# A change to a kernel

A Trainium2 kernel in Tile. Each change is traced through the code before it is run; then its result is given, and at the end why.

## The inputs

From the reference program:

~~~python
kernel_name = 'mk_gnn_resnorm_d1_gnn_r8_d3ed68'
~~~

The reference program's inputs, by name, type and shape:

~~~text
x: float32 [12500, 256]
src: int32 [212500]
dst: int32 [212500]
L0_gnn_W_gc: float32 [256, 256]
L0_gnn_b_gc: float32 [256]
L0_gnn_W_res: float32 [256, 256]
L0_gnn_b_res: float32 [256]
L0_gnn_Wg: float32 [256, 64]
L0_gnn_bg: float32 [64]
L0_gnn_w1: float32 [64, 256, 512]
L0_gnn_b1: float32 [64, 512]
L0_gnn_w2: float32 [64, 512, 256]
L0_gnn_b2: float32 [64, 256]
L0_gnn_gamma: float32 [256]
L0_gnn_beta: float32 [256]
~~~

## The kernel

This version passes the check below. Parts that the changes do not touch are left out, as marked.

~~~python
import heapq
from contextlib import ExitStack
import concourse.bass as bass
import concourse.tile as tile
from concourse import mybir
from concourse._compat import with_exitstack
F32 = mybir.dt.float32
F16 = mybir.dt.float16
BF16 = mybir.dt.bfloat16
I32 = mybir.dt.int32
U32 = mybir.dt.uint32
AF = mybir.ActivationFunctionType
# ... lines 13 to 16 left out
P = 128
N = 12500
D = 256
H = 512
E = 64
CAP = 1024
EPS = 1e-5
M = 212500
NT = (N + P - 1) // P
NP = NT * P
# ... lines 27 to 34 left out
SW = 78
SEG = -(-EC // SW)
RK = 8
GR = 12
# ... lines 39 to 44 left out
MC = UG * GR
SKIP = L - GR * P
BITS = SKIP.bit_length()
LAST = M - HE - (NL - 1) * L
assert LAST <= GR * P
ROWS = MC - (GR - -(-LAST // P))
# ... lines 51 to 53 left out
NPW = 2 * NP // PW
# ... lines 55 to 59 left out
ET = 56
NOWHERE = 2 * NP
# ... lines 62 to 76 left out
TU = 16
TA = 52
NA = TA * P
ZR = NP - NA
TOKENS_A = [
# ... lines 82 to 91 left out
SIZES_B = [TOKENS_B[r] for r in ORDER_B]
MOST_A = TOKENS_A[0] * TU
assert MOST_A <= 4 * P
WIDE = 3
RPE = CAP // P
NSLOT = E * RPE
WROW = 2 * H + 4 * D + 4
OUTSIDE = 1000000.0
GROUPS = [(t, 7) for t in range(0, 91, 7)] + [(91, 6)]
# ... lines 101 to 105 left out
def pieces_of(sizes, most):
    parts = []
    for i, size in enumerate(sizes):
        tiles = -(-size * TU // P)
        k = -(-tiles // most)
        b = 0
        for j in range(k):
            m = (tiles - b + k - j - 1) // (k - j)
            parts.append((i, b, min(m * P, size * TU - b * P)))
            b += m
    return parts
# ... lines 117 to 134 left out
):
    nc = tc.nc
    V, S, T, GP = nc.vector, nc.scalar, nc.tensor, nc.gpsimd
# ... lines 138 to 141 left out
    dram = ctx.enter_context(tc.tile_pool(name="dram", bufs=1, space=DRAM))
    const = ctx.enter_context(tc.tile_pool(name="const", bufs=1))
# ... lines 144 to 146 left out
    xw_d = dram.tile([ZR, DL], F32, name="xw_d")
    oa_d = dram.tile([sum(TOKENS_A) * TU, D], F32, name="oa_d")
    og_d = dram.tile([E * CAP + P, D], F32, name="og_d")
    acc_d = dram.tile([1 + NPW, P, PW], F32, name="acc_d")
    z_d = dram.tile([2 * ZR + E * CAP, D], F32, name="z_d")
# ... lines 152 to 163 left out
    route = ctx.enter_context(tc.tile_pool(name="route", bufs=1))
    total = route.tile([P, E], F32)
    tables = route.tile([P, 2, 2, NSLOT], I32)
    snd = route.tile([P, NSLOT], BF16)
    total_a = route.tile([P, E], F32)
    slot_a = route.tile([P, NSLOT], I32)
# ... lines 170 to 177 left out
    slot, sorted_ = tables[:, 0], tables[:, 1]
    flat = tables.rearrange("p a b c -> p (a b c)")
    accp = ctx.enter_context(tc.tile_pool(name="acc", bufs=1))
    acc = accp.tile([P, 2 * NP], F32)
    acc2 = acc.rearrange("p (h n) -> p h n", h=2)
    xs = acc.rearrange("p (t d) -> p t d", d=D)
    edge_stack = ctx.enter_context(ExitStack())
    edge = edge_stack.enter_context(tc.tile_pool(name="edge", bufs=1))
# ... lines 186 to 199 left out
    def hot(o, v2, n, g, lane_b):
        p = v2.shape[0]
        V.tensor_tensor(
# ... lines 203 to 207 left out
            op=ALU.is_equal,
# ... lines 209 to 222 left out
        of = [(y[s * up : s * up + r, :n], slice(s * n, (s + 1) * n)) for s in range(sides)]
# ... lines 224 to 228 left out
    ps2 = sums.enter_context(tc.tile_pool(name="s_ps2", bufs=2, space=PSUM))
    ps1 = sums.enter_context(tc.tile_pool(name="s_ps1", bufs=1, space=PSUM))
    inner = sums.enter_context(ExitStack())
    one = inner.enter_context(tc.tile_pool(name="s_one", bufs=1))
    hp = inner.enter_context(tc.tile_pool(name="s_hot", bufs=5))
    sp2 = inner.enter_context(tc.tile_pool(name="s_out", bufs=2))
    tab = ps1.tile([P, NSLOT], F32, name="tab")
# ... lines 236 to 246 left out
    line = line_stack.enter_context(tc.tile_pool(name="line", bufs=1))
# ... lines 248 to 256 left out
    def piece(i, n=1):
        return acc[:, i * PW : (i + n) * PW]
# ... lines 259 to 262 left out
    def scrap_of(n):
# ... lines 264 to 266 left out
        assert scrap_at <= MC
        return v
    def scrap_f(n):
# ... lines 270 to 272 left out
        assert scrap_r_at <= MC
# ... lines 274 to 302 left out
    GP.iota(
        lane_b, pattern=[[1, P]], base=0, channel_multiplier=0,
        allow_small_or_imprecise_dtypes=True,
    )
    diff = const.tile([P, P], I32)
    GP.iota(diff, pattern=[[1, P]], base=0, channel_multiplier=-1)
    place = const.tile([P, SW], F32)
    GP.iota(
        place, pattern=[[1, SW]], base=1, channel_multiplier=0,
        allow_small_or_imprecise_dtypes=True,
    )
    part_i = const.tile([P, 1], I32)
    GP.iota(part_i, pattern=[[1, 1]], base=0, channel_multiplier=1)
    slots = const.tile([P, NSLOT], F16)
    GP.iota(
        slots, pattern=[[1, NSLOT]], base=0, channel_multiplier=0,
        allow_small_or_imprecise_dtypes=True,
    )
    a = 0
    for b in sorted(set(TOKENS_A), reverse=True):
        n = TOKENS_A.count(b)
        GP.iota(
            from_a[:, a : a + n], pattern=[[b * TU, n]], base=sum(TOKENS_A[:a]) * TU,
            channel_multiplier=0, allow_small_or_imprecise_dtypes=True,
        )
        a += n
    for k, sizes in enumerate((TOKENS_A, TOKENS_B)):
        for b in set(sizes):
            a, n = sizes.index(b), sizes.count(b)
            GP.memset(room[:, k, a : a + n], float(b * TU))
    GP.iota(cen[:, :HG], pattern=[[H_STEP, HG]], base=0, channel_multiplier=0)
    GP.iota(cen[:, HG:], pattern=[[L_STEP, NL]], base=L_FROM << 8, channel_multiplier=0)
    idents = const.tile([P, 2 * P], F32)
    ident = idents[:, :P]
    V.tensor_scalar(ident, diff, 0.0, None, op0=ALU.is_equal)
    V.tensor_copy(idents[:, P:], ident)
    ident_b = scrap_of(64).bitcast(BF16)
    V.tensor_scalar(ident_b, diff, 0.0, None, op0=ALU.is_equal)
# ... lines 341 to 344 left out
    before = const.tile([P, P], BF16)
    V.tensor_scalar(before, diff, 0.0, None, op0=ALU.is_gt)
# ... lines 347 to 357 left out
    V.tensor_scalar(steps, diff, 1.0, -0.5, op0=ALU.is_equal, op1=ALU.mult)
    V.scalar_tensor_tensor(steps, ident, 0.5, steps, op0=ALU.mult, op1=ALU.add)
    wrap = const.tile([P, P], F32)
    V.tensor_scalar(wrap, diff, float(1 - P), 0.5, op0=ALU.is_equal, op1=ALU.mult)
# ... lines 362 to 364 left out
    GP.memset(zero, 0.0)
# ... lines 366 to 373 left out
    second = [(t, n) for t, n in GROUPS if t >= ET] + [(NT - 1, 1)]
# ... lines 375 to 380 left out
    for k, to in enumerate((src_col, rel)):
# ... lines 382 to 388 left out
    GP.iota(
        place.rearrange("p (s c) -> p s c", c=SW), pattern=[[0, SEG], [1, SW]], base=1,
        channel_multiplier=0, allow_small_or_imprecise_dtypes=True,
# ... lines 392 to 398 left out
    assert len(lent_rows) == EX and EX % RR == 0
# ... lines 400 to 408 left out
    def first_row(c):
        GP.indirect_dma_start(
# ... lines 411 to 433 left out
    V.scalar_tensor_tensor(key, dst_t, float(P), place, op0=ALU.mult, op1=ALU.add)
# ... lines 435 to 437 left out
    V.tensor_tensor(key, key, ends, op=ALU.mult)
# ... lines 439 to 468 left out
    V.tensor_single_scalar(some_i, top_i, 14, op=ALU.arith_shift_right)
# ... lines 470 to 498 left out
    V.tensor_single_scalar(cen, cen, 8, op=ALU.arith_shift_right)
    V.tensor_scalar(lim[:, 0], cen, float(-SL), 0.0, op0=ALU.add, op1=ALU.max)
    V.tensor_scalar_min(lim[:, 0], lim[:, 0], float(N - W))
    V.tensor_scalar(lim[:, 1], cen, float(SL), float(N - W), op0=ALU.add, op1=ALU.min)
# ... lines 503 to 541 left out
    def found(v):
        for j in range(4):
            c = 4 * v + j
            V.scalar_tensor_tensor(
                hit, lane[:, :NT], hi[:, c : c + 1], looked[(v + 1) % 2][:, j],
                op0=ALU.is_equal, op1=ALU.mult, accum_out=fac[:, c : c + 1],
# ... lines 548 to 574 left out
    def check_windows():
        junk = raw[:, 2 * EC + EC // 2 : 2 * EC + EC // 2 + HC]
        for k, (lim_of, op) in enumerate(((0.0, ALU.is_lt), (float(W), ALU.is_ge))):
# ... lines 578 to 599 left out
    def lend(n, dt, of=None):
# ... lines 601 to 604 left out
    o_his = [lend(G * NT // 2, BF16).rearrange("p (k c) -> p k c", c=NT) for _ in range(2)]
    o_los = [lend(GD * P // 2, BF16).rearrange("p (k c) -> p k c", c=P) for _ in range(2)]
    assert spot <= 3 * PW
    l_out = [late[:NL, k * GR * P : (k + 1) * GR * P] for k in range(2)]
    spot = 2 * GR * P
    s_los = [
        lend(GA * P // 2, BF16, late[:EP]).rearrange("p (k c) -> p k c", c=P) for _ in range(2)
    ]
    digs = [lend(CK * G, I32, late[:EP]) for _ in range(2)]
    hi2s = [lend(CK * G, BF16, late[:EP]).rearrange("p (k b) -> p k b", b=2) for _ in range(2)]
    lo2s = [
        lend(CK * GD, BF16, late[:EP]).rearrange("p (k g b) -> p k g b", g=GD, b=2)
        for _ in range(2)
    ]
    nbs = [lend(CK * GA, F32, late[:EP]).rearrange("p (k g) -> p k g", g=GA) for _ in range(2)]
# ... lines 620 to 624 left out
    assert spot <= 4 * PW
# ... lines 626 to 640 left out
    def marking():
        ops = []
        def each(f, a=0):
            for s, e in spans(a):
                ops.append(lambda s=s, e=e: f(s, e))
# ... lines 646 to 652 left out
        ops.append(first)
        ops.append(lambda: V.tensor_scalar(
            at_w, l_dst, n0_lane[:NL], 255.0, op0=ALU.subtract, op1=ALU.min
        ))
        each(lambda a, b: V.tensor_tensor(
            is_self[:, a:b], l_src[:, a:b], l_dst[:, a:b], op=ALU.is_equal
        ))
        each(lambda a, b: V.tensor_tensor(
            again[:, a:b], l_dst[:, a:b], l_dst[:, a - 1 : b - 1], op=ALU.is_equal
# ... lines 662 to 665 left out
        ops.append(lambda: V.scalar_tensor_tensor(
# ... lines 667 to 669 left out
        for i, (lim_of, op) in enumerate(((0.0, ALU.is_lt), (float(W), ALU.is_ge))):
            ops.append(lambda i=i, lim_of=lim_of, op=op: V.tensor_scalar(
# ... lines 672 to 680 left out
        def fit():
            V.tensor_scalar(
                fits[:, 1:2], fit_p, float(LAST - L), 0.0, op0=ALU.add, op1=ALU.is_gt
# ... lines 684 to 686 left out
        ops.append(fitting)
        ops.append(lambda: V.memset(is_self, 1.0))
        ops.append(lambda: V.tensor_tensor_scan(
            before_, is_self, left[:, :L], 0.0, op0=ALU.mult, op1=ALU.add
        ))
        ops.append(fit)
# ... lines 693 to 696 left out
        each(lambda a, b: V.scalar_tensor_tensor(
            l_buf[:, a:b], left[:, a + 1 : b + 1], float(MARK), at_w[:, a:b],
            op0=ALU.mult, op1=ALU.add,
        ))
        each(lambda a, b: V.scalar_tensor_tensor(
            l_w[:, a:b], l_w[:, a:b], float(2 * MARK), l_buf[:, a:b],
            op0=ALU.mult, op1=ALU.add,
        ))
        ops.append(lambda: V.tensor_scalar_min(l_b, before_, float(SKIP)))
# ... lines 706 to 709 left out
        ops.append(lambda: V.tensor_scalar_add(l_b, left[:, :L], -1.0))
# ... lines 711 to 715 left out
        by = 1 << bit
# ... lines 717 to 732 left out
    def lag_at(t):
        return min(LAG if t < CA else LAG_B, max(1, (ROWS - 10 - t) // 12))
    def at_row(c, f):
        heapq.heappush(todo, (c, len(given_at), f))
        given_at.append(c)
# ... lines 738 to 740 left out
    def take(name, t, f):
        queue[name].append(f)
        if len(queue[name]) == 1:
            later(t, f)
    def give(name, t, k=0.5):
        queue[name].pop(0)
# ... lines 747 to 755 left out
    turning, to_turn = [0], []
    def hold(t, f):
        to_turn.append(f)
        next_turn(t)
    def next_turn(t):
        while to_turn and turning[0] < 2:
            turning[0] += 1
            to_turn.pop(0)(t)
# ... lines 764 to 770 left out
    def one_hot(c):
        assert c < laid_to[0]
# ... lines 773 to 775 left out
        if c < NE:
            o_last[u] = V.tensor_scalar(
                o_of[u][:, j], lane, rel[:, c : c + 1], fac[:, c : c + 1],
                op0=ALU.is_equal, op1=ALU.mult,
            )
        else:
            o_last[u] = V.tensor_scalar(
                o_of[u][:, j], lane, rel[:, c : c + 1], None,
                op0=ALU.is_equal, op1=ALU.add, accum_out=o_sum[:, c % 16 : c % 16 + 1],
            )
    def row(c):
        g, j = divmod(c, GR)
        last = j == GR - 1 or c == ROWS - 1
        u, k = divmod(c, RR)
        h_row, turn_of = place_of(c)
        if c >= EA + EX:
            i = GP.indirect_dma_start(
# ... lines 793 to 797 left out
            if k == 0 and turn_of in row_last:
                sync(i, row_last.pop(turn_of))
# ... lines 800 to 809 left out
        if m == 0:
            sync(i, o_last.pop(v))
        if m == OR - 1:
            del o_of[v]
# ... lines 814 to 818 left out
    def own(g):
        if g < HG:
            return
        if (g - HG) % 4 == 0:
            n = min(4, UG - g)
            own_begins["from"] = g
            _, own_begins["n0"] = nc.values_load_multi_w_load_instructions(
# ... lines 826 to 833 left out
    def out_of(g, n, t):
# ... lines 835 to 837 left out
        p = p_of.pop(g)
# ... lines 839 to 844 left out
    def add_own(g, s, p, t):
        V.scalar_tensor_tensor(
            s[:, :D], own_of.pop(g), s[:, D:], p[:, :D], op0=ALU.mult, op1=ALU.add
# ... lines 848 to 855 left out
    begun, added, started, nodes_go = [0], [0], [-100], [False]
    BETWEEN = 12
    def to_nodes(g, q, t):
        if g % 4 == 0:
            n = min(4, UG - g)
            _, r = nc.values_load_multi_w_load_instructions(
# ... lines 862 to 878 left out
    def begin_nodes(t):
        ready = NT if added[0] == UG else first_node(added[0]) // P
        while begun[0] < NT:
            n = 2
            if begun[0] + n > ready:
                break
            between = max(6, min(BETWEEN, 2 * lag_at(t) + 2))
            at = max(t, started[0] + (3 * BETWEEN + 4 if begun[0] == TA else between))
            started[0] = at
            if at > t:
                at_row(at, lambda t, t0=begun[0], n=n: nodes(t0, n, t))
            else:
                nodes(begun[0], n, t)
            begun[0] += n
    xts = {}
    def fetch(t0):
# ... lines 895 to 897 left out
        xt = xts[t0] = two.tile([P, 2, DL], F32, name="xt", bufs=3)
        if t0 < TA:
            xt, of = xt[:, :, :D], x[t0 * P : t0 * P + (n - 1) * P + r]
        else:
            assert t0 in made and (t0 < NT - 2 or NT - 1 in made)
            of = xw_d[t0 * P - NA : t0 * P - NA + (n - 1) * P + r]
        S.dma_start(xt[:r, :n], of.rearrange("(t p) d -> p t d", p=r))
    made = set()
# ... lines 906 to 942 left out
    def nodes(t0, n, t):
        r = rows(t0)
        fetch(t0 + n)
        xt = xts.pop(t0)
        early = t0 < TA
        v = {}
        def of(name, shape, dt=F32, bufs=None):
            v[name] = two.tile(shape, dt, name=name, bufs=bufs or 3)
# ... lines 951 to 966 left out
        def turned(t):
            q = v.pop("q").rearrange("p (i k n) -> p i k n", i=2, k=2)
            S.copy(of("xT", [P, 2, 2, P], bufs=2)[:, :n, :, :r], q[:, :n, :, :r])
# ... lines 970 to 1005 left out
        def best(t):
# ... lines 1007 to 1024 left out
            for j in range(n):
                V.tensor_scalar(
                    o1[:r, j], lane_b[:r, :E], ix[:r, j, 0:1], None, op0=ALU.is_equal
                )
                V.scalar_tensor_tensor(
                    both[:r, j], lane_b[:r, :E], ix[:r, j, 1:2], o1[:r, j],
                    op0=ALU.is_equal, op1=ALU.add,
# ... lines 1032 to 1065 left out
        def ranks(t):
            for i in range(n):
# ... lines 1068 to 1072 left out
                for k in range(2):
                    V.scalar_tensor_tensor(
                        junk[:r], lane[:r, :E], v["ix"][:r, i, k : k + 1], ahead[:r],
                        op0=ALU.is_equal, op1=ALU.mult, accum_out=v["rk"][:r, i, k : k + 1],
# ... lines 1077 to 1084 left out
        def codes(t):
# ... lines 1086 to 1091 left out
            V.scalar_tensor_tensor(
                of("lo", [P, 2, 2])[:r, :n], blk[:r, :n], float(-P), rk[:r, :n],
# ... lines 1094 to 1096 left out
            V.tensor_scalar(
                code[:r, :n], blk[:r, :n], float(RPE), OUTSIDE, op0=ALU.is_ge, op1=ALU.mult
            )
            V.tensor_add(code[:r, :n], code[:r, :n], blk[:r, :n])
            V.scalar_tensor_tensor(
                code[:r, :n], ix[:r, :n], float(RPE), code[:r, :n], op0=ALU.mult, op1=ALU.add
# ... lines 1103 to 1109 left out
        def entries(i, k, t):
            at = two.tile([P, NSLOT], BF16, name="at", bufs=4)
            V.tensor_scalar(
                at[:r], slots[:r], v["code"][:r, i, k : k + 1], None, op0=ALU.is_equal
            )
            lo = v["lo"][:r, i, k : k + 1]
            vals = two.tile([P, 2, P], BF16, name="vals", bufs=4)
            V.tensor_scalar(
                vals[:r, 0], lane_b[:r], lo, float(P * (1 + t0 + i + k * NT)),
                op0=ALU.is_equal, op1=ALU.mult,
            )
            V.tensor_scalar(
                vals[:r, 1], lane_b[:r], lo, part[:r], op0=ALU.is_equal, op1=ALU.mult
            )
            later(t, lambda t: enter(i, k, at, vals, t))
        def enter(i, k, at, vals, t):
            for m in range(2):
                T.matmul(
                    tab, vals[:r, m], at[:r],
                    start=t0 + i in (0, TA) and k + m == 0,
                    stop=t0 + i in (TA - 1, NT - 1) and k + m == 2,
                )
            if t0 + i == TA - 1 and k == 1:
                at_row(t + 2, pass_a)
        (scale if early else begin)(t)
    at = 0
    def strip(n, k=1, dt=F32):
        nonlocal at
        v = []
        for _ in range(k):
            if at < NA < at + n:
                at = NP
            v.append((acc[:, at : at + n]).bitcast(dt))
            at += n
        assert at <= NP + NA
        return v
    h1_a = strip(4 * MOST_A, 2)
    xT_a = strip(2 * MOST_A, 2)
    (base_a,), (ix_at,), b1_a = strip(E), strip(8), strip(4, 2)
    w1_a, xg_a = strip(2 * H), strip(D2)
    w1_a, w2_a = w1_a + strip(2 * H), strip(4 * D, 2)
    bb_a = strip(D, 2)
    yo_a = strip(D, 3)
    (found_a,) = strip(8 * E)
    xg_a += strip(D2, 6)
    ix_at = ix_at.rearrange("p (k t) -> p k t", k=2)
# ... lines 1156 to 1162 stand in the diff
    def order_b():
        spot = 0
        def one(shape):
            nonlocal spot
            v = found_a[: shape[0], spot : spot + shape[1]]
            spot += shape[1]
            return v
        ord_p = hp_a[:1, : 2 * E].rearrange("p (k e) -> p k e", k=2)
        order_of(one, total, room[:, 1], ord_p, exp_b, over_b, True)
        V.tensor_add(over_n, over_a, over_b)
    def order_of(one, total, room, ord_p, exp, over, by_turns=False):
        junk, cnt, pos, perm = one([E, E]), one([E, 1]), one([E, 2]), one([E, E])
        V.scalar_tensor_tensor(
            junk, total[:E], 1.0, ident[:E, :E], op0=ALU.mult, op1=ALU.mult, accum_out=cnt
        )
        V.tensor_scalar(
            junk, total[:E], cnt, None, op0=ALU.is_gt, op1=ALU.add, accum_out=pos[:, 0:1]
        )
        V.scalar_tensor_tensor(
            junk, total[:E], cnt, below[:E], op0=ALU.is_equal, op1=ALU.mult,
            accum_out=pos[:, 1:2],
        )
        V.tensor_add(pos[:, 0:1], pos[:, 0:1], pos[:, 1:2])
        V.tensor_scalar(perm, lane[:E, :E], pos[:, 0:1], None, op0=ALU.is_equal)
        V.tensor_copy(pos[:, 0:1], part[:E])
        V.tensor_scalar_min(pos[:, 1:2], cnt, float(CAP))
        for k in range(2):
            T.matmul(ord_p[:, k], pos[:, k : k + 1], perm, start=True, stop=True)
        first, to = ord_p[:, 0], [exp[:, k] for k in range(2)]
        if by_turns:
            first = first.rearrange("p (h e) -> p e h", h=2)
            to = [v.rearrange("p (e h) -> p e h", h=2) for v in to]
        V.tensor_copy(to[0], first)
        V.tensor_scalar_mul(to[1], first, float(RPE))
        more = one([1, E])
# ... lines 1198 to 1205 stand in the diff
        V.tensor_scalar(slot_a, node, float(-P), 0.0, op0=ALU.add, op1=ALU.max)
        V.memset(dense_a, 0)
        spot = 0
        def one(shape):
            nonlocal spot
            v = w1_a[1][: shape[0], spot : spot + shape[1]]
            spot += shape[1]
            return v
        junk, cnt, perm = order_of(
            one, total_a, room[:, 0], hp_a[:1, : 2 * E].rearrange("p (k e) -> p k e", k=2),
            exp_a, over_a,
        )
        V.scalar_tensor_tensor(
            junk, perm, 1.0, from_a, op0=ALU.mult, op1=ALU.mult, accum_out=cnt
        )
        V.tensor_scalar_mul(junk, ident[:E, :E], cnt)
        base_p = hp_a[:, 2 * E : 3 * E]
        T.matmul(base_p, ones_f[:E], junk, start=True, stop=True)
        V.tensor_copy(base_a, base_p)
        def look_up(a):
            for k in range(2):
                for i in range(4):
                    V.scalar_tensor_tensor(
                        found_a[:, (4 * k + i) * E : (4 * k + i + 1) * E], lane[:, :E],
                        ix_a[:, k, a + i : a + i + 1], base_a,
                        op0=ALU.is_equal, op1=ALU.mult, accum_out=ix_at[:, k, i : i + 1],
                    )
            V.tensor_tensor(ix_at, ix_at, rk_a[:, :, a : a + 4], op=ALU.add)
            V.tensor_scalar_min(
                pos_a[:, :, a : a + 4], ix_at, float(sum(TOKENS_A) * TU - 1)
            )
        for a in range(0, TA, 4):
            at_row(t + 60 + 2 * a, lambda t, a=a: look_up(a))
        shares = [
            (8 * max(0.386, 0.001667 * m), 2.0 * -(-m // P)) for _, _, m in parts_a
        ]
        cost = [a + b for a, b in zip(
            [h for h, _ in shares] + [0.0], [0.0] + [o for _, o in shares]
        )]
        first = t + 34
        step = (END_A - 20 - first) / sum(cost)
        regs, done = {}, set()
        begins_at = []
        c = first
        for v in cost:
            begins_at.append(c)
            c += v * step
        begins_at.append(c)
# ... lines 1254 to 1256 left out
        def columns(q):
            i, b, m = parts_a[q]
            if i % 4 == 0:
                _, regs["sp", i // 4] = nc.values_load_multi_w_load_instructions(
# ... lines 1261 to 1272 left out
            if rest >= up:
                moves.append((0, up, 0, full + 1))
                if rest > up:
                    moves.append((up, rest, full, 1))
            else:
                if full:
                    moves.append((0, up, 0, full))
                if rest:
                    moves.append((0, rest, full, 1))
            if at and full:
                moves.append((up, P, 0, full))
            for p0, p1, k, n in moves:
                to, c = (p0 + at, g + k) if p0 < up else (p0 - up, g + k + 1)
                nc.sync.dma_start(
                    dense_a[to : to + p1 - p0, c : c + n],
                    slot_a[p0:p1, bass.ds(e * RPE + k, n)],
                )
        def weights(i):
            e = regs["sp", i // 4][i % 4]
            assert i < 2 or ("hidden", i - 2) in done
# ... lines 1293 to 1296 left out
        def weights_b(i):
            e = regs["sp", i // 4][i % 4]
            assert i < 2 or ("stored", i - 2) in done
# ... lines 1300 to 1313 left out
        def bring_rows(*q):
            to_bring.extend(q)
            while to_bring and len({*xg_at, *gathers_of(to_bring[0])}) <= len(xg_a):
                fetch_rows(to_bring.pop(0))
        def fetch_rows(q):
            for c in gathers_of(q):
                if c < turns[0]:
                    continue
                assert c == turns[0]
                g = xg_a[c % len(xg_a)]
                assert all(g is not v for v in xg_at.values())
                turns[0] += 1
                GP.indirect_dma_start(
# ... lines 1327 to 1332 left out
        def turn_rows(q, k0, t):
# ... lines 1334 to 1339 left out
            while a < to:
# ... lines 1341 to 1343 left out
                for c in range(2):
                    if p0:
                        assert w == 0
# ... lines 1347 to 1356 left out
            if to == end:
                for k in [k for k in xg_at if (k + 1) * P <= end]:
                    xg_at.pop(k)
                bring_rows()
            at_row(t + 3, lambda t: turned_rows(q, k0, w, by, t))
        def turned_rows(q, k0, w, by, t):
            assert q < 2 or ("hidden", q - 2, 3) in done
# ... lines 1364 to 1371 left out
        def hidden_a(q, j, t):
            i, b, m = parts_a[q]
            per = at_once(m)
            assert ("turned", q) in done and ("weights", i) in done
            assert all(k == q and l // per == j // per for k, l in hp_of)
            at = j % per * (4 * P // per)
# ... lines 1378 to 1386 left out
        def gelu_a(q, j):
            i, b, m = parts_a[q]
            assert q < 2 or ("last", q - 2) in done
            h1 = h1_a[q % 2].rearrange("p (j n) -> p j n", j=4)
            if j == 3 and (b * P + m) == TOKENS_A[i] * TU:
                done.add(("hidden", i))
            S.activation(
                h1[:, j, :m], hp_of.pop((q, j)), AF.Gelu, bias=b1_a[i % 2][:, j : j + 1]
            )
        outs = [0]
        def product_a(q, k, n, t):
            i, b, m = parts_a[q]
            w2 = w2_a[i % 2].rearrange("p (c d) -> p c d", d=D)
            h1 = h1_a[q % 2].rearrange("p (j n) -> p j n", j=4)
# ... lines 1401 to 1403 left out
            assert ("hidden", q, 3) in done and (q, 3) not in hp_of and ("weights_b", i) in done
# ... lines 1405 to 1417 left out
        for q, (i, b, m) in enumerate(parts_a):
# ... lines 1419 to 1436 left out
            per = at_once(m)
            for j in range(4):
                a = c + (hidden_to - c) * (j - j % per) / 4
# ... lines 1440 to 1494 left out
        to = by_group((src_col, rel)[which][:, HC:])[:, :, j : j + 4].rearrange("p g a -> p a g")
# ... lines 1496 to 1506 left out
    def marks(i):
# ... lines 1508 to 1513 left out
        V.scalar_tensor_tensor(
            rel[:, c : c + n], mark[:, i : i + n], float(-MARK), rel[:, c : c + n],
# ... lines 1516 to 1524 left out
        V.tensor_single_scalar(dig, s, 7, op=ALU.arith_shift_right)
# ... lines 1526 to 1563 left out
    def counted_c():
        V.tensor_scalar_max(d_out, deg, 1.0)
        V.tensor_sub(s_sb, d_out, d_in)
        V.tensor_single_scalar(s_sb, s_sb, 0.0, op=ALU.is_equal)
# ... lines 1568 to 1574 left out
    def counted_e():
        V.tensor_scalar_add(bad_n, bad_p, float(LAST - L))
        V.tensor_scalar(unfit_i, bad_p, float(LAST - L), 0.0, op0=ALU.add, op1=ALU.is_gt)
# ... lines 1578 to 1590 left out
    for i, (t0, n) in enumerate(second):
# ... lines 1592 to 1635 left out
        at = [(0, CA + 8), (0.24, CA + 96), (0.36, CA + 232), (1, 955)]
        for (a, r), (b, to) in zip(at, at[1:]):
# ... lines 1638 to 1643 left out
    def go(c0, c1):
# ... lines 1645 to 1651 left out
        for c in range(c0, c1):
            row(c)
            if c + MARKS < ROWS:
# ... lines 1655 to 1657 left out
            while todo and todo[0][0] <= c:
                heapq.heappop(todo)[2](c)
        while todo:
            t, _, f = heapq.heappop(todo)
# ... lines 1662 to 1667 left out
    with tc.If(unfit > 0), ExitStack() as stack:
        two = stack.enter_context(tc.tile_pool(name="g_two", bufs=2))
        a, b, r_o = (two.tile([P, NT], F32, name=n, bufs=1) for n in ("w_a", "w_b", "w_o"))
        weight(r_o, d_out, a, b)
        with tc.For_i(0, NT - 1, 1) as t:
            v = two.tile([P, D], F32, name="r_c")
# ... lines 1674 to 1676 left out
        v = two.tile([P, D], F32, name="r_c")
# ... lines 1678 to 1680 left out
        V.memset(acc, 0.0)
        V.memset(d_in, 0.0)
        def everywhere(e, n):
            s_c = two.tile([P, 1], I32, name="s_c")
            d_i = two.tile([P, 1], I32, name="d_i")
# ... lines 1686 to 1691 left out
            d_c = two.tile([P, 1], F32, name="d_c")
            V.tensor_copy(d_c, d_i)
            r_c = two.tile([P, D], F32, name="r_c")
            GP.indirect_dma_start(
# ... lines 1696 to 1700 left out
            with tc.For_i(0, NT, 1) as t:
                o_c = two.tile([P, P], F32, name="o_c")
                V.tensor_scalar(o_c, lane, d_c, None, op0=ALU.is_equal)
                V.tensor_scalar_add(d_c, d_c, float(-P))
# ... lines 1705 to 1721 left out
        nc.sync.dma_start(
            acc_d[1:].rearrange("a p f -> p a f"), acc.rearrange("p (a f) -> p a f", f=PW)
        )
    nodes_stack = sums.enter_context(ExitStack())
    two = nodes_stack.enter_context(tc.tile_pool(name="s_two", bufs=2))
    gps = [b[:, :DL] for b in banks]
    began_a = [False]
    pps = banks[0][:, DL : DL + 3 * E].rearrange("p (k e) -> p k e", e=E)
    def cleared(pieces):
        for i in pieces:
            _, u = nc.values_load_multi_w_load_instructions(
                unfit_i[0:1, 0:1],
                engines=[SP],
                min_val=0,
                max_val=1,
                skip_runtime_bounds_check_because="unfit_i is a comparison",
            )
            nc.sync.dma_start(
                piece(i), acc_d[bass.ds(u[0] * (i + 1), 1)].rearrange("a p f -> p (a f)")
            )
    with tc.manual_schedule(engines=EVERY):
        fetch(0)
        for i in range(4):
            at_row(
                CA + 4 + 20 * i if i < 3 else make_at(1) + 40,
                lambda t, i=i: cleared([3 + i, NPW - 4 + i]),
            )
        of = [*range(TA, NT - 2, 2), NT - 2, NT - 1]
        for i, t0 in enumerate(of):
            at_row(make_at(i / len(of)), lambda t, t0=t0: make(t0, t))
        nodes_go[0] = True
        begin_nodes(CA)
        go(CA, ROWS)
    nodes_stack.close()
# ... lines 1756 to 1774 stand in the diff
    V.tensor_single_scalar(second, held, P * (NT + 1) - 0.5, op=ALU.is_gt)
    V.scalar_tensor_tensor(node, second, float(-NP), held, op0=ALU.mult, op1=ALU.add)
# ... lines 1777 to 1785 stand in the diff
        wp = stack.enter_context(tc.tile_pool(name="w", bufs=3, reuse_waits="tile"))
        one = stack.enter_context(tc.tile_pool(name="x_one", bufs=1, reuse_waits="tile"))
        two = stack.enter_context(tc.tile_pool(name="x_two", bufs=2, reuse_waits="tile"))
        ps1 = stack.enter_context(tc.tile_pool(name="x_ps1", bufs=1, space=PSUM))
        ps2 = stack.enter_context(tc.tile_pool(name="x_ps2", bufs=2, space=PSUM))
        REGS = 4
        def load(e):
            of_e = wpack[bass.ds(e, 1)].rearrange("a p f -> p (a f)")
            w1 = wp.tile([P, 2 * H], F32, name="w1")
            nc.sync.dma_start(w1, of_e[:, : 2 * H])
            b1 = wp.tile([P, 4], F32, name="b1")
            nc.sync.dma_start(b1, of_e[:, 2 * H + 4 * D :])
            return w1, b1
        def load_b(e):
            of_e = wpack[bass.ds(e, 1)].rearrange("a p f -> p (a f)")
            w2 = wp.tile([P, 4 * D], F32, name="w2")
            nc.sync.dma_start(w2, of_e[:, 2 * H : 2 * H + 4 * D])
            bb = wp.tile([P, D], F32, name="bb")
            nc.sync.dma_start(bb, b2[bass.ds(e, 1)].to_broadcast([P, D]))
            return w2, bb
        def gather(at, n, of=xb_d):
            xg = []
            for k in range(n):
                g = two.tile([P, D2], F32, name="xg", bufs=13)
                GP.indirect_dma_start(
                    out=g,
                    out_offset=None,
                    in_=of,
                    in_offset=bass.IndirectOffsetOnAxis(ap=at[:, k : k + 1], axis=0),
                )
                xg.append(g)
            return xg
        def turn(xg):
# ... lines 1819 to 1825 left out
            xT = two.tile([P, 2, WIDE * P], F32, name="xT")
            V.tensor_copy(xT[:, :, : n * P], xtp[:, :, : n * P])
            return xT
        def hidden(w1, b1, xT, m):
            w1 = w1.rearrange("p (c h) -> p c h", h=H)
            h1 = two.tile([P, 4, WIDE * P], F32, name="h1")
            per = 4 if m <= P else 2 if m <= 2 * P else 1
            for j0 in range(0, 4, per):
                if j0 == 2:
                    yield h1
                hp = ps2.tile([P, 4 * P], F32, name="hp", bufs=3)
                of = {
                    j: hp[:, (j - j0) * (4 * P // per) :][:, :m] for j in range(j0, j0 + per)
# ... lines 1839 to 1848 left out
        def gates_of(xg, second):
            gate = two.tile([P, 4], F32, name="gate", bufs=4)
            for k, g in enumerate(xg):
                V.scalar_tensor_tensor(
                    gate[:, k : k + 1], second[:, k : k + 1], g[:, D + 1 :], g[:, D : D + 1],
                    op0=ALU.mult, op1=ALU.add,
                )
            return gate
        def products(w2, bb, h1, m):
            w2 = w2.rearrange("p (c d) -> p c d", d=D)
            for k in range(-(-m // P)):
                r = min(P, m - k * P)
                yp = ps2.tile([P, D], F32, name="yp")
                ends = second_products(yp, h1[:, :, k * P : k * P + r], w2, r)
                yo = two.tile([P, D], F32, name="yo", bufs=6)
                for y, c in ends:
                    V.tensor_add(yo[:r, c], y, bb[:r, c])
                yield k, r, yo
        def outputs(w2, bb, at, gate, h1, m, between=None):
            for k, r, yo in products(w2, bb, h1, m):
                if k and between:
                    between()
                V.tensor_scalar_mul(yo[:r], yo[:r], gate[:r, k : k + 1])
                st = GP.indirect_dma_start(
                    out=z_d,
                    out_offset=bass.IndirectOffsetOnAxis(ap=at[:r, k : k + 1], axis=0),
                    in_=yo[:r],
                    in_offset=None,
                )
                tc.declare_no_dep(st.ins, group="z", reason="a row of its own for each output")
                tc.add_to_no_dep_group("z", st.ins)
                yield
        def brought(u):
            y = two.tile([P, 4, D2], F32, name="cy")
            nc.sync.dma_start(
                y, xa_d[bass.ds(u * 4 * P, 4 * P)].rearrange("(t p) d -> p t d", p=P)
# ... lines 1885 to 1891 stand in the diff
                in_=of,
                in_offset=bass.IndirectOffsetOnAxis(ap=at[:, k, i : i + 1], axis=0),
            )
            return o
        def add(y, o, i, k):
            V.scalar_tensor_tensor(
                y[:, i, :D], o, y[:, i, D + k : D + k + 1], y[:, i, :D],
                op0=ALU.mult, op1=ALU.add,
            )
        def turned_nodes(y, u, h):
            q = ps1.tile([P, 4 * P], F32, name="cq")
            for i in range(4):
                T.transpose(q[:, i * P : (i + 1) * P], y[:, i, h * P : (h + 1) * P], ident)
            to = acc2[:, h, bass.ds(u * 4 * P, 4 * P)]
            yield
            S.copy(to, q)
            yield
            V.bn_stats(stat[:, h, bass.ds(u, 1)].rearrange("p a b -> p (a b)"), to)
            yield
        parts = pieces_of(SIZES_B, WIDE)
        AHEAD = 3
        xg, given, given_b, regs, gate = {}, {}, {}, {}, {}
        snd_sorted = one.tile([P, NSLOT], F32)
        def columns_of(i):
            _, regs["dve", i // REGS] = nc.values_load_multi_w_load_instructions(
                exp_b[0:1, 1, i : i + REGS],
                engines=[DVE],
                min_val=0,
                max_val=(E - 1) * RPE,
                skip_runtime_bounds_check_because="exp_b is an order of the experts",
            )
        def weights_of(q):
            if q >= len(parts) or parts[q][1]:
                return
            i = parts[q][0]
            if i % REGS == 0:
                _, regs["sp", i // REGS] = nc.values_load_multi_w_load_instructions(
# ... lines 1929 to 1933 left out
                )
            given[i] = load(regs["sp", i // REGS][i % REGS])
        def second_of(q):
            if q < len(parts) and not parts[q][1]:
                i = parts[q][0]
                given_b[i] = load_b(regs["sp", i // REGS][i % REGS])
        def table(q, k):
            i, b, m = parts[q]
            return sorted_[:, k, i * RPE + b : i * RPE + b + 4]
        def rows_of(q):
            i, b, m = parts[q]
            if b == 0:
                if i % REGS == 0:
                    columns_of(i)
                c = regs["dve", i // REGS][i % REGS]
                V.tensor_copy(
                    sorted_[:, 0, i * RPE : (i + 1) * RPE], slot[:, 0, bass.ds(c, RPE)]
                )
            xg[q] = []
            return [
                lambda k=k: xg[q].extend(gather(table(q, 0)[:, k : k + 1], 1))
                for k in range(-(-m // P))
            ]
        def ends_of(q):
            i, b, m = parts[q]
            if b == 0:
                c = regs["dve", i // REGS][i % REGS]
                V.tensor_copy(
                    sorted_[:, 1, i * RPE : (i + 1) * RPE], slot[:, 1, bass.ds(c, RPE)]
                )
                V.tensor_copy(snd_sorted[:, i * RPE : (i + 1) * RPE], snd[:, bass.ds(c, RPE)])
        def turned(q):
# ... lines 1966 to 1974 stand in the diff
            u, i = divmod(t, 4)
            if u not in ys:
                ys[u] = brought(u)
            o = bring(pos_a[:, :, u * 4 : u * 4 + 4], i, k)
            brought_.append((o, u, i, k))
        def add_next(n):
            for o, u, i, k in brought_[:n]:
                add(ys[u], o, i, k)
                if (i, k) == (3, 1):
                    to_turn.extend([(u, 0), (u, 1)])
            del brought_[:n]
        in_turn = []
        def next_steps():
            for v in in_turn[:]:
                if next(v, 0) == 0:
                    in_turn.remove(v)
        gathers = []
        def next_gather():
            if gathers:
                gathers.pop(0)()
            else:
                GP.memset(one.tile([1, 1], F32, name="between"), 0.0)
        for _ in range(AT_ONCE):
            bring_next()
        for q in range(AHEAD):
            weights_of(q)
            second_of(q)
        for q in range(AHEAD):
            for f in rows_of(q):
                f()
        slots_b()
        for q in range(AHEAD):
            ends_of(q)
        xT = turned(0)
# ... lines 2009 to 2015 stand in the diff
                halves = hidden(*given[i], xT, m)
                h1 = next(halves)
            add_next(landed)
# ... lines 2019 to 2025 stand in the diff
            if q + 1 < len(parts):
                xT = turned(q + 1)
            for k in range(n_last // 2):
                next(last)
            if more:
                next(halves, None)
                next_steps()
            for k in range(n_last // 2, n_last):
                next(last)
            weights_of(q + AHEAD)
            if q:
                second_of(q + AHEAD - 1)
            if more:
                last = outputs(*given_b[i], table(q, 1), gate.pop(q), h1, m, next_gather)
            if to_turn:
                u, h = to_turn.pop(0)
                in_turn.append(turned_nodes(ys[u], u, h))
                next(in_turn[-1])
        add_next(len(brought_))
        assert not nodes_a
        next_steps()
        for u, h in to_turn:
            in_turn.append(turned_nodes(ys[u], u, h))
            next(in_turn[-1])
            next_steps()
        next_steps()
        next_steps()
        phase.__exit__(None, None, None)
        with tc.If(nc.values_load(over_n[0:1, 0:1]) > 0):
            with tc.For_i(0, E, 1) as e:
                w1, w2 = load(e), load_b(e)
                at = two.tile([P, RPE], I32, name="at")
                V.tensor_copy(at, slot_a[:, bass.ds(e * RPE, RPE)])
                for b in range(0, RPE, 2):
                    *_, h1 = hidden(*w1, turn(gather(at[:, b : b + 2], 2, xa_d)), 2 * P)
                    for k, r, yo in products(*w2, h1, 2 * P):
                        nc.sync.dma_start(og_d[bass.ds(e * CAP + (b + k) * P, P)], yo)
            none = two.tile([P, D], F32, name="yo", bufs=6)
            V.memset(none, 0.0)
            nc.sync.dma_start(og_d[E * CAP :], none)
            late_a = one.tile([P, 2, TA], F32)
            V.tensor_scalar(
                late_a, rk_a, CAP - 0.5, float(E * CAP), op0=ALU.is_gt, op1=ALU.mult
            )
            V.scalar_tensor_tensor(late_a, ix_a, float(CAP), late_a, op0=ALU.mult, op1=ALU.add)
            V.tensor_tensor(late_a, late_a, rk_a, op=ALU.add)
            V.tensor_scalar(pos_a, late_a, float(E * CAP), None, op0=ALU.min)
            with tc.For_i(0, UNITS, 1) as u:
                y = brought(u)
                at = two.tile([P, 2, 4], I32, name="at3")
                V.tensor_copy(at, pos_a[:, :, bass.ds(u * 4, 4)])
                for i in range(4):
                    for k in range(2):
                        add(y, bring(at, i, k, og_d), i, k)
                for h in range(2):
                    for _ in turned_nodes(y, u, h):
                        pass
            for a in range(2 * (NT - TA)):
                nc.sync.dma_start(z_d[a * P : (a + 1) * P], none)
            with tc.For_i(0, E, 1) as e:
                w1, w2 = load(e), load_b(e)
                at = two.tile([P, 2, RPE], I32, name="at2")
                V.tensor_copy(at, slot[:, :, bass.ds(e * RPE, RPE)])
                second = two.tile([P, RPE], F32, name="second")
                V.tensor_copy(second, snd[:, bass.ds(e * RPE, RPE)])
                for b in range(0, RPE, 2):
                    g = gather(at[:, 0, b : b + 2], 2)
                    gb = gates_of(g, second[:, b : b + 2])
                    *_, h1 = hidden(*w1, turn(g), 2 * P)
                    for _ in outputs(*w2, at[:, 1, b : b + 2], gb, h1, 2 * P):
                        pass
    with ExitStack() as stack:
        one = stack.enter_context(tc.tile_pool(name="f_one", bufs=1, reuse_waits="tile"))
        two = stack.enter_context(tc.tile_pool(name="f_two", bufs=2, reuse_waits="tile"))
        xq = stack.enter_context(tc.tile_pool(name="f_x", bufs=6, reuse_waits="tile"))
        zq_stack = stack.enter_context(ExitStack())
        zq = zq_stack.enter_context(tc.tile_pool(name="f_z", bufs=4, reuse_waits="tile"))
        ps1 = stack.enter_context(tc.tile_pool(name="f_ps1", bufs=1, space=PSUM))
        ps2 = stack.enter_context(tc.tile_pool(name="f_ps2", bufs=5, space=PSUM))
# ... lines 2105 to 2108 left out
        z4 = z_d[: 2 * ZR].rearrange("(k t p) d -> p k t d", p=P, k=2)
# ... lines 2110 to 2153 left out
        xq_b = stack.enter_context(tc.tile_pool(name="f_xb", bufs=4, reuse_waits="tile"))
# ... lines 2155 to 2173 left out
        base = one.tile([P, 2], F32)
        V.tensor_mul(base, mean, amp)
        V.tensor_sub(base, bet, base)
        d_amp = one.tile([P, 2, P], F32)
        d_base = one.tile([P, 2, P], F32)
        for h in range(2):
            V.tensor_scalar_mul(d_amp[:, h], ident, amp[:, h : h + 1])
            V.tensor_scalar_mul(d_base[:, h], ident, base[:, h : h + 1])
        for g, units in enumerate(sets):
            st = two.tile([P, 16, 6], F32, name="st")
            if g == 1:
                V.memset(st, 0.0)
            m, gap, ve, less, rs, q_ = (
                two.tile([P, 16], F32, name=name)
                for name in ("m", "gap", "ve", "less", "rs", "rsq")
            )
            V_ = GP if g < len(sets) - 2 else V
            at = 0
            for u in units:
# ... lines 2193 to 2197 left out
                for h in range(2 * by_act):
                    y = acc2[:, h, t0 * P : (t0 + n - 1) * P + r]
                    if u in (1, 3, 5):
                        GP.tensor_scalar(
                            y, y, amp[:, h : h + 1], base[:, h : h + 1],
# ... lines 2203 to 2205 left out
                    S.activation(
                        y, y, AF.Identity, bias=base[:, h : h + 1], scale=amp[:, h : h + 1]
# ... lines 2208 to 2238 left out
                if squared:
                    V.tensor_scalar_mul(m[:, of], m[:, of], -1.0 / D)
                    for i in range(n):
                        S.activation(
                            two.tile([P, D], F32, name="junk"), z[:, i], AF.Square,
# ... lines 2244 to 2266 left out
            for u in units:
# ... lines 2268 to 2270 left out
                for i in range(n):
                    if u % 2 == 0 and n == 8:
                        GP.tensor_scalar(
# ... lines 2274 to 2322 left out
~~~

## The check

Each version is built for the chip and then run in the instruction-level simulator with its race detector on. The run must end, and the outputs must be finite and agree with the reference within bounds. A version can fail by a data race, a semaphore race, a deadlock, NaN or inf, wrong values, a read of memory that it has not written, or a refusal by the build. The simulator fills memory that was never written with NaN and refuses most reads of bytes that still belong to an earlier tile. Tile gives a tile its slot at its first write; tiles of one tag take their slots in the order in which the code first writes them, while other ready work may be reordered; a deadlock over slots is found when the kernel is built.

## Change 1, to the kernel above

~~~diff
--- before.py
+++ after.py
@@ -1156,7 +1156,11 @@
     ROWS_A = sum(TOKENS_A) * TU
     dense_a = flat[:, 3 * D : 3 * D + -(-ROWS_A // P)]
     parts_a = [(i, 0, n * TU) for i, n in enumerate(TOKENS_A)]
-    END_A = ROWS + 20
+    END_A = ROWS + 4
+    early_co = [
+        acc[:, a + i * D : a + (i + 1) * D]
+        for a, n in ((NP, 16), (8 * MOST_A, 12)) for i in range(n)
+    ]
     exp_b = route.tile([1, 2, E], I32)
     over_b = route.tile([1, 1], F32)
     over_n = route.tile([1, 1], I32)
@@ -1198,8 +1202,17 @@
         V.tensor_tensor(more, ord_p[:, 1], room, op=ALU.is_gt)
         V.tensor_reduce(over, more, axis=AX.X, op=ALU.add)
         return junk, cnt, perm
+    rank_b, to_b = (sorted_[:, k].bitcast(F32) for k in range(2))
     def pass_a(t):
         began_a[0] = True
+        GP.iota(
+            rank_b, pattern=[[0, E], [P, RPE]], base=0, channel_multiplier=1,
+            allow_small_or_imprecise_dtypes=True,
+        )
+        GP.iota(
+            to_b, pattern=[[CAP, E], [P, RPE]], base=2 * ZR, channel_multiplier=1,
+            allow_small_or_imprecise_dtypes=True,
+        )
         second, node = (v[:, :NSLOT] for v in xT_a)
         V.tensor_single_scalar(second, tab, P * (NT + 1) - 0.5, op=ALU.is_gt)
         V.scalar_tensor_tensor(node, second, float(-NP), tab, op0=ALU.mult, op1=ALU.add)
@@ -1756,19 +1769,9 @@
     inner.close()
     phase = tc.manual_schedule(engines=EVERY)
     phase.__enter__()
-    held, second, node, rank, to = (
-        v[:, k * NSLOT : (k + 1) * NSLOT] for v, n in ((h1_a[0], 3), (h1_a[1], 2)) for k in range(n)
-    )
-    GP.iota(
-        rank, pattern=[[0, E], [P, RPE]], base=0, channel_multiplier=1,
-        allow_small_or_imprecise_dtypes=True,
-    )
-    GP.iota(
-        to, pattern=[[CAP, E], [P, RPE]], base=2 * ZR, channel_multiplier=1,
-        allow_small_or_imprecise_dtypes=True,
-    )
+    held, second, node = (h1_a[0][:, k * NSLOT : (k + 1) * NSLOT] for k in range(3))
     V.tensor_tensor(
-        held.rearrange("p (e b) -> p e b", b=RPE), rank.rearrange("p (e b) -> p e b", b=RPE),
+        held.rearrange("p (e b) -> p e b", b=RPE), rank_b.rearrange("p (e b) -> p e b", b=RPE),
         total_a[:, :, None].to_broadcast([P, E, RPE]), op=ALU.add,
     )
     V.scalar_tensor_tensor(held, held, CAP - 0.5, tab, op0=ALU.is_lt, op1=ALU.mult)
@@ -1777,9 +1780,9 @@
     V.tensor_scalar(slot[:, 0], node, float(-P - NA), 0.0, op0=ALU.add, op1=ALU.max)
     def slots_b():
         V.tensor_copy(snd, second)
-        V.scalar_tensor_tensor(to, held, 0.0, to, op0=ALU.is_equal, op1=ALU.mult)
-        V.scalar_tensor_tensor(to, second, float(ZR), to, op0=ALU.mult, op1=ALU.add)
-        V.tensor_tensor(slot[:, 1], to, slot[:, 0], op=ALU.add)
+        V.scalar_tensor_tensor(to_b, held, 0.0, to_b, op0=ALU.is_equal, op1=ALU.mult)
+        V.scalar_tensor_tensor(to_b, second, float(ZR), to_b, op0=ALU.mult, op1=ALU.add)
+        V.tensor_tensor(slot[:, 1], to_b, slot[:, 0], op=ALU.add)
     sums.close()
     edge_stack.close()
     with ExitStack() as stack:
@@ -1885,7 +1888,7 @@
             )
             return y
         def bring(at, i, k, of=oa_d):
-            o = two.tile([P, D], F32, name="co", bufs=6)
+            o = early_co.pop(0) if early_co else two.tile([P, D], F32, name="co", bufs=6)
             GP.indirect_dma_start(
                 out=o,
                 out_offset=None,
@@ -1966,9 +1969,12 @@
             i, b, m = parts[q]
             gate[q] = gates_of(xg[q], snd_sorted[:, i * RPE + b : i * RPE + b + 4])
             return turn(xg.pop(q))
-        AT_ONCE = 4
+        AT_ONCE, BY_PART = len(early_co), 3
         nodes_a = [(t, k) for t in range(TA) for k in range(2)]
-        per = (len(nodes_a) - AT_ONCE) / (len(parts) - 5)
+        first_co = AT_ONCE // BY_PART
+        per = (len(nodes_a) - AT_ONCE) / (len(parts) - 5 - first_co)
+        def begun_by(q):
+            return max(0, int((q - first_co) * per))
         ys, brought_, to_turn = {}, [], []
         def bring_next():
             t, k = nodes_a.pop(0)
@@ -2009,7 +2015,7 @@
         begun, last = 0, None
         for q in range(len(parts) + 1):
             more = q < len(parts)
-            landed = max(0, len(brought_) - begun)
+            landed = min(BY_PART, len(brought_) - begun)
             n_last = -(-parts[q - 1][2] // P) if q else 0
             if more:
                 i, b, m = parts[q]
@@ -2019,7 +2025,7 @@
             if q + AHEAD < len(parts):
                 gathers += rows_of(q + AHEAD)
                 ends_of(q + AHEAD)
-            begun = min(len(nodes_a), int((q + 1) * per) - int(q * per)) * more
+            begun = min(len(nodes_a), begun_by(q + 1) - begun_by(q)) * more
             gathers += [bring_next] * begun
             for _ in range(max(1, len(gathers) + 1 - n_last)):
                 next_gather()
~~~

### Trace

1. The hunks in order:
 - `END_A` goes from `ROWS + 20` to `ROWS + 4`. `early_co` names 28 slices of `acc`: 16 from column NP and 12 from column `8 * MOST_A`, each 256 wide.
 - `rank_b, to_b` name `sorted_[:, 0]` and `sorted_[:, 1]` as F32. Both iotas move into `pass_a` on GP.
 - The old iotas and the h1_a[1] slices go. `held` reads `rank_b`.
 - `slots_b` reads and rewrites `to_b`, then writes `slot[:, 1]`.
 - `bring` takes its destination from `early_co` first, then from tag "co" (bufs=6).
 - `AT_ONCE` goes from 4 to 28, with `BY_PART = 3`, a new `per` and `begun_by`.
 - `landed` becomes `min(BY_PART, len(brought_) - begun)`.
 - `begun` uses `begun_by`.

2. END_A. In the printed lines it enters `step = (END_A - 20 - first) / sum(cost)`, so part A's rows are compressed by 16 in total. The done-set asserts depend on relative row order, and their scheduling lines (1419 to 1436) are left out. Nothing printed shows an assert failing.

3. Does `rank_b` or `to_b` hit live bytes? `tables` is [P, 2, 2, 512], so flat columns 0 to 1023 are `slot` and 1024 to 2047 are `sorted_`. `dense_a` starts at 768. `MOST_A <= 512` gives ROWS_A at most 64 * 512 = 32768, hence at most 256 columns, ending at 1024 or earlier. It stays outside `sorted_`. Other uses of `flat` are in omitted lines and are left aside.

4. Who writes `rank_b` before its read? `GP.iota(rank_b, ...)` in `pass_a`, queued by `at_row(t + 2, pass_a)`, runs inside `go`, and `held` reads it afterwards. The output is 512 F32 columns, 64 by 8, as before. The largest `to_b` value is below 2 * 5888 + 65536 = 77312, exact in F32. GP writes SBUF, which is legal, and the tile dependency orders GP before V.

5. Do the sorted tables overwrite these too soon? `rows_of(0..2)` writes `sorted_[:, 0, ...]` after `held` has read `rank_b`. `slots_b()` follows and reads `to_b`. Only then do `ends_of(0..2)` write `sorted_[:, 1, ...]`. The calls stand in that order and the accesses are to one tile, so this closes.

6. Does `early_co` cover `held`, `second` or `node`? Those occupy acc 0 to 1535 in h1_a[0]. The first slice group starts at 12544. The second starts at `8 * MOST_A`, past both h1_a strips. No overlap. Part A's strips under the slices are finished by program order, and the same-tile dependencies make the new GP writes wait for their last readers.

7. Does `turned_nodes` overwrite an unread `early_co` slice? Unit u writes 512u to 512u+511 for h=0, and the same plus 12544 for h=1. Unit 0, h=1, covers slices 0 and 1, used by (t, k) = (0, 0) and (0, 1). It is queued only after (3, 1), item 7, is added. Unit 3 is queued after item 31, when all 28 slices have been added. Unit 1 covers slices 2 and 3, already read. This closes.

8. What else does `bring_next` allocate? Its lines are `u, i = divmod(t, 4)` and `if u not in ys: ys[u] = brought(u)`, and `brought` has `y = two.tile([P, 4, D2], F32, name="cy")` followed by `nc.sync.dma_start(y, ...)`. The pool is `tc.tile_pool(name="x_two", bufs=2, ...)`, and "cy" gives no bufs of its own, so the tag has two slots. The diff leaves that line alone.

9. Walk `for _ in range(AT_ONCE): bring_next()` with AT_ONCE = 28. `early_co` is evaluated at full length because nothing is popped before `AT_ONCE` is set.
 - Items 0 to 7 are t = 0 to 3: item 0 writes cy tile 0 (slot 0).
 - Items 8 to 15 are t = 4 to 7: item 8 writes cy tile 1 (slot 1).
 - Item 16 is t = 8, u = 2: a third cy tile needs a slot.
 - Item 24 is t = 12, u = 3: a fourth.
 Before the change the loop ran 4 items, t = 0 and 1, with one cy tile.

10. Can slot 0 be free at item 16? Tile 0 is later read and rewritten by `add(ys[0], ...)` on V, reached only through `add_next(landed)` in the main loop, and read by `T.transpose(... y[:, i, ...])` in `turned_nodes(ys[0], 0, h)`. With BY_PART = 3, `landed` is at most 3, so trip 0 adds items 0 to 2, trip 1 items 3 to 5, and trip 2 items 6 and 7, which puts (0, 0) and (0, 1) into `to_turn`. Unit 0's first transposes are issued at the end of trip 2, the second half's a trip later.

11. Could other order save it? The phase is `tc.manual_schedule(engines=EVERY)`, so the printed order is each engine's order. On SP the queue is brought(0), brought(1), brought(2), brought(3), then the register loads and weight loads of `weights_of(0..2)` and `second_of(0..2)`. On PE, the transposes of `turned(0)` and the `hidden` matmuls for parts 0, 1 and 2 precede unit 0's transposes. The first of those matmuls need `w1` from `given[0]`, loaded on SP behind brought(2). So brought(2) waits for PE to release cy slot 0, PE waits for w1, and w1 waits behind brought(2). The wait is a cycle.

12. The "co" tag. `early_co` removes the first 28 allocations, so its six slots are not pressed in the first loop. Later, `brought_` keeps roughly 28 outstanding items while `add_next` consumes up to 3 per trip. If many are outstanding beyond six non-early ones, that tag may stall as well. With `begun_by` zero until `first_co` = 9, the backlog shrinks to about one item by q = 9, and new items then start from six slots. The later rate depends on `len(parts)`, which is not printed. This is secondary, as step 11 is reached earlier.

13. Weighing. The moved iotas, the `early_co` overlaps and the tables close. The finding is the "cy" tag: two slots, four tiles opened before any of them is read for the last time, on every schedule that the manual order permits. Forecast: a slot deadlock, found when the kernel is built, at the third "cy" tile.

Verdict before the run: it deadlocks (chance of passing: 5 in 100).

### Result

The version deadlocked.

~~~text
DeadlockException: Deadlock detected!
Tile cy_22643 (needed by I-22644, InstDMACopy from kernel.py::1886) is waiting for a slot of tag 'cy' (without tag= or offset=, a tile's tag is its name) of pool 'x_two' (bufs=2); all of that tag's slots are held by cy_22591, cy_22617.
If the tiles on a line above must be live at the same time, raise bufs= for their tag or give some of them another tag.
  line 2325, in kernel: with tile.TileContext(nc) as tc:
~~~

## Trying a fix

Steps 9 to 11 found it: tile cy_22643, the third written by the DMA at line 1886, needs a slot while cy_22591 and cy_22617 hold both of tag 'cy' (bufs=2). A repair must open units near their adds; more slots would cost unprinted space.

~~~diff
--- before.py
+++ after.py
@@ -1980,14 +1980,18 @@
             t, k = nodes_a.pop(0)
             u, i = divmod(t, 4)
+            o = bring(pos_a[:, :, u * 4 : u * 4 + 4], i, k)
+            brought_.append((o, u, i, k))
+        def open_unit(u):
             if u not in ys:
                 ys[u] = brought(u)
-            o = bring(pos_a[:, :, u * 4 : u * 4 + 4], i, k)
-            brought_.append((o, u, i, k))
         def add_next(n):
             for o, u, i, k in brought_[:n]:
+                open_unit(u)
                 add(ys[u], o, i, k)
                 if (i, k) == (3, 1):
                     to_turn.extend([(u, 0), (u, 1)])
             del brought_[:n]
+            for _, u, _, _ in brought_[:BY_PART]:
+                open_unit(u)
         in_turn = []
         def next_steps():
@@ -2003,4 +2007,5 @@
         for _ in range(AT_ONCE):
             bring_next()
+        add_next(0)
         for q in range(AHEAD):
             weights_of(q)
~~~

Unit 0 opens before the loop. Item 7 is added in trip 2, and unit 0's transposes stand at the ends of trips 2 and 3; unit 2 opens in trip 4, so two cy slots suffice. Later units keep that distance at three adds a trip. The 28 gathers still start early, and no space is added. Risks are a hidden use of `sorted_` or `acc` in left-out lines, and "co" if `per` exceeds three. Chance of passing: 77 in 100.

The patched version passed the check.

The run confirms that the order now builds with two "cy" slots and that the values hold in the simulator; the patched version was not run on a chip. The patch cures the fault and keeps the 28 early gathers and `BY_PART`. It gives up opening units 1 to 3 before the main loop: unit 1 opens in trip 1, unit 2 in trip 4. The moved iotas and the `END_A` hunk were not tested alone.

## Why change 1 failed

A tile takes its slot at its first write, so when a tag's slots are all held, that write waits for the last use of a tile that holds one. In a phase whose engine orders are fixed, the build deadlocks when that last use can be reached only through work that stands behind the waiting write. Here the third "cy" write stood on SP ahead of the weight loads that PE needs before it reaches unit 0's transposes. Before the change `AT_ONCE` was 4, so the opening loop touched nodes 0 and 1 only. It opened one "cy" tile, and the further units opened inside the main loop, among the adds and transposes that free a slot.

On a chip. The build stops while the instructions are being ordered, so no program exists and nothing reaches a chip.

The trace in hindsight. The forecast was right by the true cause, and steps 8 to 11 decided it. Step 10 has one false count: "trip 2 items 6 and 7". With three adds a trip, trip 2 adds items 6, 7 and 8; item 7 still queues unit 0, so nothing changes. Step 12's doubt about the six "co" slots is settled for the build, since the patched version keeps that tag and `early_co` and is not refused. Its phrase "keeps roughly 28 outstanding items" is false as a description of later trips: no new item begins before q = 9, and by then 27 of the 28 have been added. Steps 2 and 3 left the part A scheduling lines and other uses of `flat` open; the patched version keeps both hunks and passes. Step 6 relied on strip positions that depend on `MOST_A`, whose value is not printed.

To carry over. When a prefetch count is raised in a manually ordered phase, count every tile that the repeated helper opens, not only the buffer that was enlarged, and compare the number opened before the first one's last use with that tag's slots. Where the number is larger, check whether that last use depends on work that stands behind the waiting write.
